# Retiming the weight-quantisation pipeline: new per-stage slab tables, earlier slab loads, and the matching order of work on all engines

A Trainium2 kernel in raw Bass, reviewed for correctness before it was run.

## The reference

~~~python
import numpy as np
import jax
import jax.numpy as jnp
def _softmax(x, axis=-1):
    return jax.nn.softmax(x, axis=axis)
def _gelu(x):
    return jax.nn.gelu(x, approximate=True)
def _silu(x):
    return jax.nn.silu(x)
def _sigmoid(x):
    return jax.nn.sigmoid(x)
def _layernorm(x, axis=-1, eps=1e-05):
    m = jnp.mean(x, axis=axis, keepdims=True)
    v = jnp.var(x, axis=axis, keepdims=True)
    return (x - m) / jnp.sqrt(v + eps)
def _scatter_add(tgt, idx, src, axis=0):
    return tgt.at[idx].add(src)
def _segment_sum(src, seg, n):
    return jax.ops.segment_sum(src, seg, n)
kernel_name = 'mk_decoder_preln_d1_seqx_r4_25f238'
def setup_inputs(seed: int=0):
    np.random.seed(seed)
    _w = jnp.asarray
    def _rec_inputs():
        import jax
        import jax.numpy as jnp
        _rk = jax.random.key(seed)
        x = -0.000125 + 0.9999 * jax.random.normal(jax.random.fold_in(_rk, 1), (16, 128, 512), jnp.float32)
        _lenS = 128 - jax.random.randint(jax.random.fold_in(_rk, 7), (16,), 0, max(1, 128 // 4) + 1, jnp.int32)
        _lenS2 = 128 - jax.random.randint(jax.random.fold_in(_rk, 8), (16,), 0, max(1, 128 // 4) + 1, jnp.int32)
        _ctx_2048P = jax.random.normal(jax.random.fold_in(_rk, 11), (16, 16, 512), jnp.float32)
        _ctx_2048c = jax.random.dirichlet(jax.random.fold_in(_rk, 511), 0.3 * jnp.ones((16,), jnp.float32), (16, 128))
        _ctx_2048t = jnp.einsum('bsk,bkd->bsd', _ctx_2048c, _ctx_2048P)
        _ctx_2048t = _ctx_2048t * jax.lax.rsqrt(jnp.mean(jnp.square(_ctx_2048t)) + 1e-12) * 0.953939
        ctx_2048 = -0.000514642 + 1.00011 * (_ctx_2048t + 0.3 * jax.random.normal(jax.random.fold_in(_rk, 611), (16, 128, 512), jnp.float32))
        _validS = jnp.arange(128)[None, :] < _lenS[:, None]
        _validS2 = jnp.arange(128)[None, :] < _lenS2[:, None]
        _causal = jnp.tril(jnp.ones((128, 128), dtype=bool))
        mask_BxS2_bk0 = jnp.logical_not(jnp.broadcast_to(_validS2[:, :], (16, 128)))
        return (x, ctx_2048, mask_BxS2_bk0)
    x, ctx_2048, mask_BxS2_bk0 = _rec_inputs()
    def _L0_attn_setup():
        import jax, jax.numpy as jnp
        import numpy as np
        import math
        B, S, D, H = (4, 512, 512, 16)
        HD = D // H
        def _alibi_slopes(n_heads):
            return jnp.asarray([2.0 ** (-8.0 / n_heads * (h + 1)) for h in range(n_heads)], dtype=jnp.float32)
        key = jax.random.key(seed)
        ks = jax.random.split(key, 10)
        w = lambda k: jax.random.normal(k, (D, D), dtype=jnp.float32) * 0.02
        b = lambda k: jax.random.normal(k, (D,), dtype=jnp.float32) * 0.01
        return {'hidden_states': jax.random.normal(ks[0], (B, S, D), dtype=jnp.float32), 'Wq': w(ks[1]), 'bq': b(ks[2]), 'Wk': w(ks[3]), 'bk': b(ks[4]), 'Wv': w(ks[5]), 'bv': b(ks[6]), 'Wo': w(ks[7]), 'bo': b(ks[8]), 'alibi_slopes': _alibi_slopes(H)}
    _L0_attn_all = _L0_attn_setup()
    _L0_attn_in = {k: v for k, v in _L0_attn_all.items() if k in ('Wq', 'bq', 'Wk', 'bk', 'Wv', 'bv', 'Wo', 'bo', 'alibi_slopes')}
    del _L0_attn_all
    def _L0_xattn_setup():
        import jax, jax.numpy as jnp
        import numpy as np
        key = jax.random.key(seed)
        k1, k2, k3 = jax.random.split(key, 3)
        B, S, D, M = (8, 512, 512, 128)
        hidden_states = jax.random.normal(k1, (B, S, D), dtype=jnp.float32)
        memory_tokens = jax.random.normal(k2, (B, M, D), dtype=jnp.float32)
        memory_mask = jax.random.randint(k3, (B, M), 0, 2).astype(jnp.bool_)
        return {'hidden_states': hidden_states, 'memory_tokens': memory_tokens, 'memory_mask': memory_mask}
    _L0_xattn_all = _L0_xattn_setup()
    _L0_xattn_in = {k: v for k, v in _L0_xattn_all.items() if k in ()}
    del _L0_xattn_all
    def _L0_ffn_setup():
        import jax, jax.numpy as jnp
        import numpy as np
        B, S, H, I = (1, 64, 512, 1536)
        def _quantized_matmul(x, w, scale):
            wq = w.astype(jnp.float8_e4m3fn).astype(x.dtype)
            y = jnp.einsum('bsi,io->bso', x, wq)
            return y * scale
        key = jax.random.key(seed)
        ks = jax.random.split(key, 7)
        return {'x': jax.random.normal(ks[0], (B, S, H), dtype=jnp.float32), 'gate_w': jax.random.normal(ks[1], (H, I), dtype=jnp.float32) * 0.02, 'up_w': jax.random.normal(ks[2], (H, I), dtype=jnp.float32) * 0.02, 'down_w': jax.random.normal(ks[3], (I, H), dtype=jnp.float32) * 0.02, 'gate_scale': jax.random.uniform(ks[4], (I,), dtype=jnp.float32, minval=0.5, maxval=1.5), 'up_scale': jax.random.uniform(ks[5], (I,), dtype=jnp.float32, minval=0.5, maxval=1.5), 'down_scale': jax.random.uniform(ks[6], (H,), dtype=jnp.float32, minval=0.5, maxval=1.5)}
    _L0_ffn_all = _L0_ffn_setup()
    _L0_ffn_in = {k: v for k, v in _L0_ffn_all.items() if k in ('gate_w', 'up_w', 'down_w', 'gate_scale', 'up_scale', 'down_scale')}
    del _L0_ffn_all
    return {'x': x, 'ctx_2048': ctx_2048, 'mask_BxS2_bk0': mask_BxS2_bk0, 'L0_attn_Wq': _L0_attn_in['Wq'], 'L0_attn_bq': _L0_attn_in['bq'], 'L0_attn_Wk': _L0_attn_in['Wk'], 'L0_attn_bk': _L0_attn_in['bk'], 'L0_attn_Wv': _L0_attn_in['Wv'], 'L0_attn_bv': _L0_attn_in['bv'], 'L0_attn_Wo': _L0_attn_in['Wo'], 'L0_attn_bo': _L0_attn_in['bo'], 'L0_attn_alibi_slopes': _L0_attn_in['alibi_slopes'], 'L0_ffn_gate_w': _L0_ffn_in['gate_w'], 'L0_ffn_up_w': _L0_ffn_in['up_w'], 'L0_ffn_down_w': _L0_ffn_in['down_w'], 'L0_ffn_gate_scale': _L0_ffn_in['gate_scale'], 'L0_ffn_up_scale': _L0_ffn_in['up_scale'], 'L0_ffn_down_scale': _L0_ffn_in['down_scale']}
def reference(x, ctx_2048, mask_BxS2_bk0, L0_attn_Wq, L0_attn_bq, L0_attn_Wk, L0_attn_bk, L0_attn_Wv, L0_attn_bv, L0_attn_Wo, L0_attn_bo, L0_attn_alibi_slopes, L0_ffn_gate_w, L0_ffn_up_w, L0_ffn_down_w, L0_ffn_gate_scale, L0_ffn_up_scale, L0_ffn_down_scale):
    import jax
    import jax.numpy as jnp
    def _L0_attn_ref(hidden_states, Wq, bq, Wk, bk, Wv, bv, Wo, bo, alibi_slopes):
        import jax, jax.numpy as jnp
        import numpy as np
        import math
        B, S, D, H = (4, 512, 512, 16)
        HD = D // H
        def _alibi_slopes(n_heads):
            return jnp.asarray([2.0 ** (-8.0 / n_heads * (h + 1)) for h in range(n_heads)], dtype=jnp.float32)
        Bn, t, _ = hidden_states.shape
        split = lambda x: x.reshape(Bn, t, H, HD).transpose(0, 2, 1, 3)
        q = split(hidden_states @ Wq.T + bq)
        k = split(hidden_states @ Wk.T + bk)
        v = split(hidden_states @ Wv.T + bv)
        scores = jnp.einsum('bhsd,bhtd->bhst', q, k)
        pos = jnp.arange(t)
        rel = (pos[None, :] - pos[:, None]).astype(scores.dtype)
        bias = alibi_slopes[:, None, None] * rel
        scores = (scores + bias[None]) / math.sqrt(HD)
        scores = 30.0 * jnp.tanh(scores / 30.0)
        causal = pos[:, None] >= pos[None, :]
        scores = jnp.where(causal[None, None], scores, -jnp.inf)
        probs = jax.nn.softmax(scores, axis=-1)
        ctx = jnp.einsum('bhst,bhtd->bhsd', probs, v)
        ctx = ctx.transpose(0, 2, 1, 3).reshape(Bn, t, D)
        return ctx @ Wo.T + bo
    def _L0_xattn_ref(hidden_states, memory_tokens, memory_mask):
        import jax, jax.numpy as jnp
        import numpy as np
        B, S, D = hidden_states.shape
        scale = 1.0 / jnp.sqrt(jnp.asarray(D, hidden_states.dtype))
        scores = jnp.einsum('bsd,bmd->bsm', hidden_states, memory_tokens) * scale
        neg_inf = jnp.asarray(-1e+30, scores.dtype)
        scores = jnp.where(memory_mask[:, None, :], scores, neg_inf)
        attn = jax.nn.softmax(scores, axis=-1)
        readout = jnp.einsum('bsm,bmd->bsd', attn, memory_tokens)
        valid_b = jnp.any(memory_mask, axis=-1)
        out = jnp.where(valid_b[:, None, None], readout, jnp.zeros_like(readout))
        return out
    def _L0_ffn_ref(x, gate_w, up_w, down_w, gate_scale, up_scale, down_scale):
        import jax, jax.numpy as jnp
        import numpy as np
        B, S, H, I = (1, 64, 512, 1536)
        def _quantized_matmul(x, w, scale):
            wq = w.astype(jnp.float8_e4m3fn).astype(x.dtype)
            y = jnp.einsum('bsi,io->bso', x, wq)
            return y * scale
        gate = jax.nn.silu(_quantized_matmul(x, gate_w, gate_scale))
        up = _quantized_matmul(x, up_w, up_scale)
        fuse = gate * up
        return _quantized_matmul(fuse, down_w, down_scale)
    x = x + _L0_attn_ref(_layernorm(x, axis=-1), L0_attn_Wq, L0_attn_bq, L0_attn_Wk, L0_attn_bk, L0_attn_Wv, L0_attn_bv, L0_attn_Wo, L0_attn_bo, L0_attn_alibi_slopes)
    x = x + _L0_xattn_ref(_layernorm(x, axis=-1), ctx_2048, mask_BxS2_bk0)
    x = x + _L0_ffn_ref(_layernorm(x, axis=-1), L0_ffn_gate_w, L0_ffn_up_w, L0_ffn_down_w, L0_ffn_gate_scale, L0_ffn_up_scale, L0_ffn_down_scale)
    return x
_drawn_inputs = setup_inputs
def setup_inputs(seed=0):
    import zlib
    import numpy as np
    out = dict(_drawn_inputs(seed))
    spreads = {}
    factors = {'L0_attn_Wq': 7.435,
     'L0_attn_bq': 53.141,
     'L0_attn_Wk': 7.128,
     'L0_attn_bk': 64.0,
     'L0_attn_bv': 8.0,
     'L0_attn_bo': 6.472,
     'L0_attn_alibi_slopes': 4.259}
    for name, (base, spread) in spreads.items():
        noise = np.random.default_rng([zlib.crc32(name.encode()), seed]).standard_normal(out[name].shape)
        drawn = base * np.exp(spread * noise) if base else spread * noise
        out[name] = jnp.asarray(drawn.astype(out[name].dtype))
    for name, factor in factors.items():
        out[name] = (out[name] * factor).astype(out[name].dtype)
    return out
~~~

## The kernel before

This version passed the check below.

Parts that the change does not touch are left out, as marked.

~~~python
from contextlib import ExitStack
import concourse.bass as bass
from concourse import mybir
B, S, D, H, F = 16, 128, 512, 16, 1536
HD = D // H
P = 128
KT = D // P
GT = 4
G = B // GT
TG = GT * S
HG = H // 4
FT = F // P
EPS = 1e-5
CAP = 30.0
X_SCALE = float(D) ** -0.5
NEG = 1e30
UNBOUNDED = 3e38
EXPONENT_BITS = 0x7F800000
MIN_NORMAL = 2.0 ** -6
ROUNDER = 1.5 * 2.0 ** 20
OVERFLOWS = 2.0 ** 128 / 464.0
ALU = mybir.AluOpType
ACT = mybir.ActivationFunctionType
AX = mybir.AxisListType
F32 = mybir.dt.float32
F32R = mybir.dt.float32r
U32 = mybir.dt.uint32
I32 = mybir.dt.int32
U8 = mybir.dt.uint8
Q_BANK, K_BANK, S_BANK, C_BANK, E_BANK = 0, 1, 2, 6, 7
T2_BANK, RO_BANK, XS_BANK, PT_BANK = 2, 3, 4, 5
F_BANK = 5
Q_BUFS = 6
SLABS = 3 * FT
GU_SLABS = 2 * FT
PLACES = (4, 5, 10, 11, 0, 1, 6, 7, 2, 3, 8, 9)
DOWN_FIRST = 8
ROUNDED = ((0, 2, 1, 2), (4, 4, 0, 2)) + ((4, 3, 0, 2),) * (G - 2)
FLAGGED = ((0, 0, 1, 1), (4, 5, 0, 2)) + ((3, 5, 0, 2),) * (G - 2)
PREPARED = ((2, 1, 1, 2), (4, 4, 0, 2)) + ((4, 3, 0, 2),) * (G - 2)
FIRST, REST, ALL = slice(0, P), slice(P, D), slice(0, D)
W_PARTS = ((0, FIRST), (1, FIRST), (0, REST), (1, REST), (2, ALL), (3, ALL))
V_PART, WO_PART = 4, 5
def slabs_at(table, g, hg):
    first = sum(map(sum, table[:g])) + sum(table[g][:hg])
    return range(first, first + table[g][hg])
def slabs_after(table):
    return range(sum(map(sum, table)), SLABS)
def build(nc, x, memT, mem, mask, wT, small, bo, gate_w, up_w, down_w, down_s, out):
    quantized = nc.dram_tensor("quantized", [SLABS, P, 512], F32).ap()
    with ExitStack() as ctx:
        def sb(name, shape, dt, where=ctx):
            return where.enter_context(nc.sbuf_tensor(name, shape, dt))
        def sem(name):
            return ctx.enter_context(nc.semaphore(name))
        bank = [ctx.enter_context(nc.psum_tensor(f"bank{n}", [P, 512], F32)) for n in range(8)]
        x_res = sb("x_res", [P, B, D], F32)
        xn2 = sb("xn2", [P, GT, D], F32)
        identity = sb("identity", [P, P], F32)
        bn = [sb(f"bn{n}", [P, GT, 6], F32) for n in range(2)]
        mv = [sb(f"mv{n}", [P, GT, 2], F32) for n in range(2)]
        var_eps = [sb(f"var_eps{n}", [P, GT], F32) for n in range(2)]
        rstd = [sb(f"rstd{n}", [P, GT], F32) for n in range(2)]
        minus_half = sb("minus_half", [P, GT], F32)
        shift = sb("shift", [P, GT], F32)
        bv_hi = sb("bv_hi", [P, KT], F32R)
        bv_lo = sb("bv_lo", [P, KT], F32R)
        small_c = sb("small_c", [P, 4 * HG + 2 * FT], F32)
        bq_c, bk_c, bv_c, slope_p = (small_c[:, n * HG:(n + 1) * HG] for n in range(4))
        gate_c, up_c = (small_c[:, 4 * HG + n * FT:4 * HG + (n + 1) * FT] for n in range(2))
        half_gate = sb("half_gate", [P, FT], F32)
        fuse_c = sb("fuse_c", [P, FT], F32)
        ones = sb("ones", [P, P], F32)
        sums_to = sb("sums_to", [P, GT, HD], F32)
        rec = sb("rec", [P, S], F32)
        flags = sb("flags", [P, GU_SLABS], F32)
        flag = sb("flag", [P, 1], F32)
        valid = sb("valid", [P, GT], F32)
        x_bias = sb("x_bias", [P, 2], F32)
        x_den = sb("x_den", [P, 2], F32)
        x_rec = sb("x_rec", [P, 2], F32)
        x_w = sb("x_w", [P, 2], F32)
        part_i = sb("part_i", [P, 1], I32)
        bits_i = sb("bits_i", [P, 2], I32)
        odd = sb("odd", [P, 2], F32)
# ... lines 86 to 93 left out
        R_WO, R_XT, R_CT, R_END = 12288, 16384, 20480, 24576
# ... lines 95 to 107 left out
        with att:
# ... lines 109 to 116 left out
            ctxT = sb("ctxT", [P, TG], F32, att)
            q_w = sb("q_w", [P, Q_BUFS, 512], F32, att)
            q_m = sb("q_m", [P, 2, 512], F32, att)
            q_j = sb("q_j", [P, 2, 512], F32, att)
# ... lines 121 to 139 left out
        x_group_loaded = [sem(f"x_group_loaded{g}") for g in range(G)]
        raw_loaded = [sem(f"raw_loaded{n}") for n in range(len(W_PARTS))]
        small_loaded, bo_loaded, mask_loaded = sem("small_loaded"), sem("bo_loaded"), sem("mask_loaded")
        first_rstd = sem("first_rstd")
# ... lines 144 to 161 left out
        xs_ready, xs_exped, xs_weight = sem("xs_ready"), sem("xs_exped"), sem("xs_weight")
        q_loaded = [sem(f"q_loaded{n}") for n in range(Q_BUFS)]
        q_stored = [sem(f"q_stored{n}") for n in range(Q_BUFS)]
        q_step, q_prepared, q_sum, q_rounded = sem("q_step"), sem("q_prepared"), sem("q_sum"), sem("q_rounded")
        q_over, q_flag, q_flagged, flag_summed = sem("q_over"), sem("q_flag"), sem("q_flagged"), sem("flag_summed")
# ... lines 167 to 190 left out
        def stored(n):
            return q_stored[n % Q_BUFS], 16 * (n // Q_BUFS + 1)
        def lane_two(g):
            return G - 1 + g
        block = ctx.enter_context(nc.Block())
        @block.tensor
        def _(pe):
# ... lines 198 to 207 left out
            def products(dst, pairs):
                for n, (stationary, moving) in enumerate(pairs):
                    ins = pe.matmul(dst, stationary, moving, start=(n == 0), stop=(n == len(pairs) - 1))
                return ins
            def turn_x(g, i, b):
# ... lines 213 to 215 left out
            def v_proj(g, i, b):
                wait_drained(pe, ("N", g, i))
                if g == 0:
                    pe.wait_ge(w_lo_made, V_PART + 1)
                dst, done = take(("V", g, i), b)
                t = slice(i * S, (i + 1) * S)
# ... lines 222 to 224 left out
            def wo_proj(g, i, b):
                pe.wait_ge(ctx_lo, (g + 1) * HG)
                if g == 0:
                    pe.wait_ge(w_lo_made, WO_PART + 1)
                dst, done = take(("WO", g, i), b)
                t = slice(i * S, (i + 1) * S)
# ... lines 231 to 259 left out
            def scores(g, hg):
                dst = [take(("S", g, hg, j), S_BANK + j) for j in range(4)]
                if g == 0 and hg == 0:
                    pe.wait_ge(bias_made, 2 * HG)
                for j in range(4):
# ... lines 265 to 329 left out
                    products(dst[:], [(gu_w[:, PLACES[f], w, k], part[:, k]) for k in range(KT) for part in x3[g]])\
                        .then_inc(done, 1)
            def turn_x3(g, i, b):
                dst, done = take(("T3", g, i), b)
                pe.wait_ge(xn_ready[1], lane_two(g) * GT + i + 1)
                transposes(dst, xn2[:, i, :]).then_inc(done, 1)
            def down(g, i, b, first=0, last=FT):
                if first == 0:
                    take(("D", g, i), b)
                dst, done = bank[b], filled[b]
                t = slice(i * S, (i + 1) * S)
                for f in range(first, last):
                    if i == 0:
                        pe.wait_ge(f_lo_ready, g * FT + f + 1)
                    if g == 0 and i == 0 and f in (0, DOWN_FIRST):
                        pe.wait_ge(down_loaded if f == 0 else down_late_loaded, 16)
                    for n, part in enumerate((f_hi, f_lo)):
                        ins = pe.matmul(dst[:], part[:, f, t], down_q[:, f], start=(f + n == 0), stop=(f + n == FT))
                if last == FT:
                    ins.then_inc(done, 1)
            def bias_through():
                pe.wait_ge(bv_split, 2)
                pe.wait_ge(w_lo_made, WO_PART + 1)
                dst, done = take(("BO",), PT_BANK)
                products(dst[:], [(part[:, k:k + 1].to_broadcast([P, P]), w[:, k]) for k in range(KT)
                                  for part, w in ((bv_hi, wo_hi), (bv_hi, wo_lo), (bv_lo, wo_hi))]).then_inc(done, 1)
            def flag_sum():
                dst, done = take(("F",), F_BANK)
                pe.wait_ge(flag_summed, 1)
                pe.matmul(dst[:, 0:1], ones[:], flag[:], start=True, stop=True).then_inc(done, 1)
            pe.wait_ge(identity_made, 1)
            for i in range(GT):
                turn_x(0, i, S_BANK + i)
            first_qk("Q")
            first_qk("K")
            for g in range(G):
                scores(g, 0)
                qk_proj("Q", g, 1)
                if g >= 2:
                    cross(g - 2, 2)
                qk_proj("K", g, 1)
                if g >= 2:
                    cross(g - 2, 3)
                for i in range(GT):
                    v_proj(g, i, (C_BANK, E_BANK, Q_BANK, K_BANK)[i])
                    if g == 0 and i == 1:
                        bias_through()
                    if g >= 2 and i != 2:
                        cross(g - 2, (4, 5, None, 6)[i], RO_BANK if i < 3 else Q_BANK)
                context(g, 0)
                scores(g, 1)
                qk_proj("Q", g, 2)
                qk_proj("K", g, 2)
                if g:
                    for i in range(GT):
                        wo_proj(g - 1, i, (C_BANK, E_BANK, Q_BANK, K_BANK)[i])
                context(g, 1)
                scores(g, 2)
                qk_proj("Q", g, 3)
                qk_proj("K", g, 3)
                for i in range(GT):
                    turn_x(g + 1, i, (S_BANK, S_BANK + 1, K_BANK, Q_BANK)[i])
                if g == G - 1:
                    flag_sum()
                context(g, 2)
                scores(g, 3)
                if g < G - 1:
                    qk_proj("Q", g + 1, 0)
                    if g:
                        cross(g - 1, 0)
                    qk_proj("K", g + 1, 0)
                    if g:
                        cross(g - 1, 1)
                    context(g, 3)
            gate_up(0, 0, (0, 1))
            cross(G - 2, 0)
            gate_up(0, 1, (PT_BANK, RO_BANK))
            context(G - 1, 3)
            cross(G - 2, 1)
            for f in range(2, FT):
                pair = ((0, 1), (6, 7))[f % 2]
                gate_up(0, f, pair[::-1] if 4 <= f < 8 else pair)
                if f < 7:
                    cross(G - 2, f)
                else:
                    cross(G - 1, f - 7)
                if 3 <= f < 7:
                    wo_proj(G - 1, f - 3, (6, 0)[f % 2])
            for g in range(G):
                if g:
                    for f in range(FT):
# ... lines 421 to 437 left out
        def _(sp):
            x_t = x.rearrange("b s d -> s b d")
            def weights(n):
                m, cols = W_PARTS[n]
                sp.dma_start(raw[m].rearrange("p (k n) -> p k n", k=KT)[:, :, cols],
                             wT[m].rearrange("(k p) n -> p k n", p=P)[:, :, cols]).then_inc(raw_loaded[n], 16)
            for i in range(GT):
                sp.dma_start(x_res[:, i, :], x_t[:, i, :]).then_inc(x_first_loaded[i], 16)
            sp.dma_start(small_c[:], small).then_inc(small_loaded, 16)
            weights(0)
            weights(1)
            weights(2)
            weights(3)
            weights(V_PART)
            sp.dma_start(bo_b[:], bo.partition_broadcast(P)).then_inc(bo_loaded, 16)
            weights(WO_PART)
            sp.dma_start(mask_u8[:].rearrange("p b s -> p (b s)"), mask.partition_broadcast(P)).then_inc(mask_loaded, 16)
            def load_slab(n):
                if n >= SLABS:
                    return
                dst = q_w[:, n % Q_BUFS, :]
                if n >= Q_BUFS:
                    sp.wait_ge(*stored(n - Q_BUFS))
                    sp.wait_ge(q_over, n - Q_BUFS + 1)
                if n < GU_SLABS:
                    src = (gate_w, up_w)[n % 2].rearrange("(k p) (f m) -> f p k m", p=P, m=P)[n // 2]
                    sp.dma_start(dst.rearrange("p (k m) -> p k m", k=KT), src).then_inc(q_loaded[n % Q_BUFS], 16)
                else:
                    src = down_w.rearrange("(f p) n -> f p n", p=P)[n - GU_SLABS]
                    sp.dma_start(dst, src).then_inc(q_loaded[n % Q_BUFS], 16)
            def store_slab(n):
                wait_rounded(sp, n)
                sp.dma_start(quantized[n], q_w[:, n % Q_BUFS, :]).then_inc(q_stored[n % Q_BUFS], 16)
            def load_memT(g, i):
                if g:
                    wait_filled(sp, ("XS", g - 1, i))
                else:
                    sp.wait_ge(w_lo_made, WO_PART + 1)
                sp.dma_start(memT_sb[:, i], memT[g * GT + i].rearrange("(k p) m -> p k m", p=P)).then_inc(memT_loaded[i], 16)
            def load_mem(g, i):
                if g:
                    wait_filled(sp, ("RO", g - 1, i))
                sp.dma_start(mem_sb[:, i, :], mem[g * GT + i]).then_inc(mem_loaded[i], 16)
            def load_gate_up(f):
                for n in (2 * f, 2 * f + 1):
                    sp.wait_ge(*stored(n))
                sp.dma_start(gu_w[:, PLACES[f]].rearrange("p w k n -> p w (k n)").bitcast(F32),
                             quantized[2 * f:2 * f + 2].rearrange("w p n -> p w n")).then_inc(gu_loaded[f], 16)
            for m in range(G - 1):
                sp.wait_ge(w_lo_made, m + 3)
                sp.dma_start(x_res[:, GT * (m + 1):GT * (m + 2), :], x_t[:, GT * (m + 1):GT * (m + 2), :])\
                    .then_inc(x_group_loaded[m + 1], 16)
            for n in range(Q_BUFS):
                load_slab(n)
            def slab_steps(slabs):
                for n in slabs:
                    store_slab(n)
                    load_slab(n + Q_BUFS)
            for g in range(G):
                for hg in range(HG):
                    slabs = slabs_at(ROUNDED, g, hg)
                    if hg == 0 and g == G - 1:
                        slab_steps(slabs[:2])
                        slabs = slabs[2:]
                        wait_filled(sp, ("V", g, GT - 1))
                        for f in range(4):
                            load_gate_up(f)
                    if hg == (0 if g == G - 1 else 1) and g:
                        for i in range(GT):
                            load_memT(g - 1, i)
                        for i in range(GT):
                            load_mem(g - 1, i)
                    if g == G - 1 and hg == 3:
                        wait_filled(sp, ("K", g, HG - 1))
                        for f in range(4, FT):
                            load_gate_up(f)
                    slab_steps(slabs)
            slab_steps(slabs_after(ROUNDED))
            for i in range(GT):
                load_memT(G - 1, i)
            for i in range(GT):
                load_mem(G - 1, i)
            for n in range(SLABS - Q_BUFS, SLABS):
                sp.wait_ge(*stored(n))
            wait_filled(sp, ("WO", G - 1, GT - 1))
            sp.dma_start(down_q[:, 0:DOWN_FIRST].bitcast(F32),
                         quantized[GU_SLABS:GU_SLABS + DOWN_FIRST].rearrange("f p n -> p f n")).then_inc(down_loaded, 16)
            wait_filled(sp, ("XS", G - 1, GT - 1))
            sp.dma_start(down_c[:], down_s.partition_broadcast(P)).then_inc(down_c_loaded, 16)
            wait_filled(sp, ("U", 0, FT - 1))
            sp.dma_start(down_q[:, DOWN_FIRST:].bitcast(F32),
                         quantized[GU_SLABS + DOWN_FIRST:].rearrange("f p n -> p f n")).then_inc(down_late_loaded, 16)
            for t in range(B):
                sp.wait_ge(y_ready, t + 1)
                sp.dma_start(out[t], y_sb[:, t % 2, :]).then_inc(y_stored[t % 2], 16)
            sp.wait_ge(y_stored[0], 16 * B // 2)
            sp.wait_ge(y_stored[1], 16 * B // 2)
        @block.gpsimd
        def _(pool):
# ... lines 537 to 560 left out
            def causal(g, hg):
                for j in range(4):
                    pool.wait_ge(exped, (g * HG + hg) * 4 + j + 1)
                    pool.affine_select(out=probs[:, j], in_=probs[:, j], compare_op=ALU.is_ge, fill=0.0,
                                       base=0, pattern=[[0, GT], [1, S]], channel_multiplier=-1).then_inc(masked, 1)
            def round_slabs(slabs):
                for n in slabs:
                    w, m = q_w[:, n % Q_BUFS, :], q_m[:, n % 2, :]
                    pool.wait_ge(q_prepared, n + 1)
                    pool.tensor_tensor(w, w, m, ALU.add).then_inc(q_sum, 1)
                    pool.wait_ge(q_sum, n + 1)
                    pool.tensor_tensor(w, w, m, ALU.subtract).then_inc(q_rounded, 1)
            def flag_slabs(slabs):
                for n in slabs:
                    if n >= GU_SLABS:
                        w = q_w[:, n % Q_BUFS, :]
                        pool.wait_ge(q_flag, n + 1)
                        pool.tensor_tensor(w, w, q_j[:, n % 2, :], ALU.add).then_inc(q_flagged, 1)
            def add_bo(g, i):
                pool.wait_ge(xn_ready[0], (g + 1) * GT)
                if g == 0:
                    wait_drained(pool, ("BO",))
                pool.tensor_tensor(token_tile(g, i), token_tile(g, i), bo_b[:], ALU.add).then_inc(bo_added, 1)
            pool.wait_ge(bits_cast, 1)
            pool.tensor_scalar(even[:], odd[:], -1.0, 1.0, ALU.mult, ALU.add).then_inc(slope_step, 1)
            pool.tensor_scalar(minus_odd[:], odd[:, 0:1], -1.0, 1.0, ALU.mult, ALU.mult).then_inc(slope_step, 1)
            for i in range(GT):
                pool.wait_ge(eps_added[0], i + 1)
                pool.tensor_tensor(rstd[0][:, i:i + 1], var_eps[0][:, i:i + 1], minus_half[:, i:i + 1], ALU.pow)\
                    .then_inc(first_rstd, 1)
            pool.wait_ge(small_loaded, 16)
            pool.tensor_scalar(slope_hi[:], slope_p[:], 1.0, 1.0, ALU.mult, ALU.mult).then_inc(slope_step, 1)
            pool.wait_ge(slope_step, 3)
            pool.tensor_tensor(slope_lo[:], slope_p[:], slope_hi[:].bitcast(F32), ALU.subtract).then_inc(slope_step, 1)
            pool.tensor_scalar(slope_part[:], slope_hi[:].bitcast(F32), even[:, 1:2], 1.0, ALU.mult, ALU.mult)\
                .then_inc(slope_step, 1)
            pool.wait_ge(slope_step, 5)
            pool.tensor_scalar(slope_lo[:], slope_lo[:], odd[:, 1:2], 1.0, ALU.mult, ALU.mult).then_inc(slope_step, 1)
            pool.wait_ge(slope_step, 6)
            pool.tensor_tensor(slope_part[:], slope_part[:], slope_lo[:], ALU.add).then_inc(slope_step, 1)
            pool.wait_ge(slope_step, 7)
            pool.tensor_scalar(in_left[:], slope_part[:], odd[:, 0:1], 1.0, ALU.mult, ALU.mult).then_inc(slope_step, 1)
            pool.tensor_scalar(in_right[:], slope_part[:], even[:, 0:1], 1.0, ALU.mult, ALU.mult).then_inc(slope_step, 1)
            for g in range(G):
                slabs = slabs_at(ROUNDED, g, 0)
                if g:
                    round_slabs(slabs[:1])
                causal(g, 0)
                if g:
                    low_part(g - 1, 3)
                    norm_scale(0, g + 1)
                    for i in range(2):
                        add_bo(g, i)
                    round_slabs(slabs[1:])
                else:
                    for i in range(GT):
                        add_bo(g, i)
                    round_slabs(slabs)
                flag_slabs(slabs_at(FLAGGED, g, 0))
                slabs = slabs_at(ROUNDED, g, 1)
                if g:
                    round_slabs(slabs[:1])
                else:
                    norm_scale(0, g + 1)
                causal(g, 1)
                if g == 0:
                    low_part(g, 0)
                    round_slabs(slabs)
                else:
                    for i in range(2, GT):
                        add_bo(g, i)
                    round_slabs(slabs[1:])
                flag_slabs(slabs_at(FLAGGED, g, 1))
                if g:
                    low_part(g, 0)
                if g:
                    norm_scale(1, g - 1)
                slabs = slabs_at(ROUNDED, g, 2)
                if g:
                    round_slabs(slabs[:1])
                causal(g, 2)
                low_part(g, 1)
                round_slabs(slabs[1:] if g else slabs)
                flag_slabs(slabs_at(FLAGGED, g, 2))
                slabs = slabs_at(ROUNDED, g, 3)
                if g:
                    round_slabs(slabs[:1])
                causal(g, 3)
                low_part(g, 2)
                round_slabs(slabs[1:] if g else slabs)
                flag_slabs(slabs_at(FLAGGED, g, 3))
            def ffn_low(g, f):
                pool.wait_ge(f_hi_ready, g * FT + f + 1)
                pool.tensor_tensor(f_lo[:, f, :], fused[:, f % 2, :], f_hi[:, f, :].bitcast(F32),
                                   ALU.subtract).then_inc(f_lo_ready, 1)
            late, flagged = slabs_after(ROUNDED), slabs_after(FLAGGED)
            ffn_low(0, 0)
            low_part(G - 1, 3)
            ffn_low(0, 1)
            round_slabs(late[:1])
            for f in range(2, FT):
                ffn_low(0, f)
                round_slabs(late[f - 1:f])
                flag_slabs(flagged[f - 2:f - 1])
                if f == 6:
# ... lines 666 to 668 left out
            for g in range(1, G):
                for f in range(FT):
                    ffn_low(g, f)
                    if f == 6 and g < G - 1:
                        norm_scale(1, lane_two(g + 1))
        @block.scalar
        def _(act):
            def weight_high(n):
                m, cols = W_PARTS[n]
                act.wait_ge(raw_loaded[n], 16)
                dst = w_hi[:, m] if m < 3 else wo_hi
# ... lines 680 to 706 left out
            def context_high(g, hg):
                if g and hg == 0:
                    wait_filled(act, ("WO", g - 1, GT - 1))
                wait_drained(act, ("C", g, hg))
                act.activation(cT_hi[:, hg, :], ctxT[:], ACT.Copy).then_inc(ctx_hi, 1)
            def flag_slabs(slabs):
                for n in slabs:
                    w, over = q_w[:, n % Q_BUFS, :], q_j[:, n % 2, :]
                    act.wait_ge(q_rounded, n + 1)
                    if n - 2 >= GU_SLABS:
# ... lines 717 to 751 left out
            k_out(0, 0)
            weight_high(V_PART)
            for g in range(G):
                flagged = slabs_at(FLAGGED, g, 0)
                for j in range(4):
                    tanh(g, 0, j)
# ... lines 758 to 769 left out
                else:
                    weight_high(WO_PART)
                for i in range(GT):
                    if i < 3:
                        v_out(g, i)
                        if g >= 2 and i < 2:
                            cross(g - 2, 4 + i)
                        flag_slabs(flagged[i:i + 1 if i < 2 else None])
# ... lines 778 to 787 left out
                else:
                    norm_apply(g + 1)
                flag_slabs(slabs_at(FLAGGED, g, 1))
                if g:
                    context_high(g, 0)
# ... lines 793 to 799 left out
                for i in range(GT):
                    x_high(g + 1, i)
                flag_slabs(slabs_at(FLAGGED, g, 2))
                if g < G - 1:
                    for j in range(4):
# ... lines 805 to 813 left out
                    context_high(g, 2)
                    flag_slabs(slabs_at(FLAGGED, g, 3))
            def x3_high(g):
                for i in range(GT):
# ... lines 818 to 823 left out
            def high(g, f):
                wait_drained(act, ("U", g, f))
                if g == 0 and f == 1:
                    act.wait_ge(bo_added, B)
                if g == 0 and f == 2:
                    wait_filled(act, ("C", G - 1, HG - 1))
                if g == 0 and f == 6:
                    act.wait_ge(ctx_lo, G * HG)
                    for n in range(SLABS - Q_BUFS, SLABS):
                        act.wait_ge(*stored(n))
                if g == 0 and f == FT - 1:
                    wait_filled(act, ("XS", G - 1, GT - 1))
                act.activation(f_hi[:, f, :], fused[:, f % 2, :], ACT.Copy).then_inc(f_hi_ready, 1)
            late = slabs_after(FLAGGED)
            act.wait_ge(fuse_c_made, 3)
            for j in range(4):
# ... lines 840 to 848 left out
            gate(0, 1)
            flag_slabs(slabs_at(FLAGGED, G - 1, 3))
            high(0, 1)
            cross(G - 2, 1)
# ... lines 853 to 873 left out
        def _(dve):
# ... lines 875 to 928 left out
            def cross(g, k):
# ... lines 930 to 942 left out
                if 0 <= k - 1 < GT:
# ... lines 944 to 950 left out
                    dve.tensor_reduce(x_bias[:, n:n + 1], x_sc[:, n, :], AX.X, ALU.max, negate=True)\
                        .then_inc(xs_ready, 1)
            def prepare_slabs(slabs):
                for n in slabs:
                    w, m = q_w[:, n % Q_BUFS, :], q_m[:, n % 2, :]
                    dve.wait_ge(q_loaded[n % Q_BUFS], 16 * (n // Q_BUFS + 1))
                    if n > 1:
                        dve.wait_ge(q_rounded, n - 1)
                    dve.tensor_scalar(m.bitcast(U32), w.bitcast(U32), EXPONENT_BITS, None, ALU.bitwise_and).then_inc(q_step, 1)
                    dve.wait_ge(q_step, n + 1)
                    dve.tensor_scalar(m, m, MIN_NORMAL, ROUNDER, ALU.max, ALU.mult).then_inc(q_prepared, 1)
            def weight_low(n):
                m, cols = W_PARTS[n]
                dve.wait_ge(w_hi_made, n + 1)
                hi, lo = (w_hi[:, m], w_lo[:, m]) if m < 3 else (wo_hi, wo_lo)
                dve.tensor_tensor(lo[:, :, cols], raw[m].rearrange("p (k n) -> p k n", k=KT)[:, :, cols],
                                  hi[:, :, cols].bitcast(F32), ALU.subtract).then_inc(w_lo_made, 1)
            dve.wait_ge(part_made, 1)
            dve.tensor_scalar(bits_i[:, 0:1], part_i[:], 1, None, ALU.bitwise_and).then_inc(bits_made, 1)
            dve.tensor_scalar(bits_i[:, 1:2], part_i[:], 2, 1, ALU.bitwise_and, ALU.logical_shift_right).then_inc(bits_made, 1)
            dve.wait_ge(bits_made, 2)
            dve.tensor_copy(odd[:], bits_i[:]).then_inc(bits_cast, 1)
            def first_shift(i):
                dve.wait_ge(first_rstd, i + 1)
                dve.tensor_scalar(shift[:, i:i + 1], mv[0][:, i, 0:1], rstd[0][:, i:i + 1], -1.0, ALU.mult, ALU.mult)\
                    .then_inc(shift_made, 1)
            for i in range(GT):
                dve.wait_ge(x_first_loaded[i], 16)
                norm_stats(0, 0, i, token_tile(0, i))
                dve.wait_ge(bn_done[0], i + 1)
                dve.bn_aggr(mv[0][:, i, :], bn[0][:, i, :]).then_inc(var_ready[0], 1)
                dve.wait_ge(var_ready[0], i + 1)
                dve.tensor_scalar(var_eps[0][:, i:i + 1], mv[0][:, i, 1:2], EPS, None, ALU.add).then_inc(eps_added[0], 1)
                if 1 <= i < 3:
                    first_shift(i - 1)
            dve.wait_ge(xn_ready[0], 2)
            for i in range(2, GT):
                dve.wait_ge(first_rstd, i + 1)
                dve.tensor_scalar(xn1[:, i, :], token_tile(0, i), mv[0][:, i, 0:1], rstd[0][:, i:i + 1],
                                  ALU.subtract, ALU.mult).then_inc(xn_ready[0], 1)
            x_low(0, 0)
            x_low(0, 1)
            weight_low(0)
            x_low(0, 2)
            x_low(0, 3)
            weight_low(1)
            dve.wait_ge(slope_step, 9)
            dve.wait_ge(place_made, 1)
            for hg in range(HG):
                dve.tensor_scalar(bias_l[:, hg, :], place_n[:], even[:, 0:1], in_left[:, hg:hg + 1], ALU.mult, ALU.add)\
                    .then_inc(bias_made, 1)
                dve.tensor_scalar(bias_r[:, hg, :], place_n[:], minus_odd[:], in_right[:, hg:hg + 1], ALU.mult, ALU.add)\
                    .then_inc(bias_made, 1)
            for n in range(2, len(W_PARTS)):
                weight_low(n)
            dve.wait_ge(small_loaded, 16)
            dve.tensor_scalar(half_gate[:], gate_c[:], 0.5, None, ALU.mult).then_inc(fuse_c_made, 1)
            dve.tensor_tensor(fuse_c[:], gate_c[:], up_c[:], ALU.mult).then_inc(fuse_c_made, 1)
            dve.tensor_copy(bv_hi[:], bv_c[:]).then_inc(bv_split, 1)
            dve.wait_ge(bv_split, 1)
            dve.tensor_tensor(bv_lo[:], bv_c[:], bv_hi[:].bitcast(F32), ALU.subtract).then_inc(bv_split, 1)
            dve.wait_ge(fuse_c_made, 2)
            dve.tensor_scalar(fuse_c[:], fuse_c[:], 0.5, None, ALU.mult).then_inc(fuse_c_made, 1)
            def next_stats(g):
                if g < G:
                    dve.wait_ge(x_group_loaded[g], 16)
                for i in range(GT):
                    norm_stats(0, g, i, token_tile(g % G, i))
                norm_moments(0, g)
            for g in range(G):
                if g:
                    normalize_context(g - 1, 3)
                slabs = slabs_at(PREPARED, g, 0)
                if g >= 2:
                    cross(g - 2, 2)
                    prepare_slabs(slabs[:1])
                    cross(g - 2, 3)
                    prepare_slabs(slabs[1:2])
                    cross(g - 2, 4)
                    prepare_slabs(slabs[2:3])
                    cross(g - 2, 5)
                    prepare_slabs(slabs[3:])
                    cross(g - 2, 6)
                else:
                    if g == 0:
                        next_stats(1)
                        bias_out()
                    prepare_slabs(slabs)
                if g:
                    masks(g - 1)
                normalize_context(g, 0)
                slabs = slabs_at(PREPARED, g, 1)
                if g == 0:
                    norm_apply(0, 1, 1)
                else:
                    norm_shift(g + 1)
                prepare_slabs(slabs[:1])
                if g:
                    wo_out(g - 1, 0)
                    prepare_slabs(slabs[1:2])
                    wo_out(g - 1, 1)
                    prepare_slabs(slabs[2:])
                    wo_out(g - 1, 2)
                    wo_out(g - 1, 3)
                    norm_moments(1, g - 1)
                if g == G - 1:
                    dve.wait_ge(q_flag, GU_SLABS)
                    dve.tensor_reduce(flag[:], flags[:], AX.X, ALU.add).then_inc(flag_summed, 1)
                normalize_context(g, 1)
                if g:
                    norm_apply(1, g - 1, g - 1)
                prepare_slabs(slabs_at(PREPARED, g, 2))
                if g == G - 1:
                    src = wait_filled(dve, ("F",))
                    dve.tensor_tensor(fuse_c[:], fuse_c[:], src[:, 0:1].to_broadcast([P, FT]), ALU.add)\
                        .then_inc(drain_sem(("F",)), 1)
                    wait_drained(dve, ("F",))
                for i in range(GT):
                    x_low(g + 1, i)
                normalize_context(g, 2)
                slabs = slabs_at(PREPARED, g, 3)
                prepare_slabs(slabs[:1])
                if g < G - 1:
                    next_stats(g + 2)
                    if g:
                        cross(g - 1, 1)
                prepare_slabs(slabs[1:])
            def x3_low(g):
                for i in range(GT):
                    b, _ = seat["T3", g, i]
                    dve.wait_ge(x3_hi_ready, (g - 1) * GT + i + 1)
                    dve.tensor_tensor(cT_lo[:, :, i * S:(i + 1) * S], bank[b][:].rearrange("p (k s) -> p k s", k=KT),
                                      cT_hi[:, :, i * S:(i + 1) * S].bitcast(F32), ALU.subtract)\
                        .then_inc(drain_sem(("T3", g, i)), 1)
            def fuse(g, f):
                at = g * FT + f
                gates, _ = seat["G", g, f]
                dve.wait_ge(tanh_ready, at + 1)
                dve.scalar_tensor_tensor(silu2[:, f % 2, :], tanh_g[:, f % 2, :], 1.0, bank[gates][:], ALU.add, ALU.mult)\
                    .then_inc(drain_sem(("G", g, f)), 1)
                wait_drained(dve, ("G", g, f))
                ups = wait_filled(dve, ("U", g, f))
                if at >= 2:
# ... lines 1094 to 1096 left out
            def y_out(g):
                for i in range(GT):
# ... lines 1099 to 1106 left out
                    dve.tensor_tensor(y_sb[:, t % 2, :], y_sb[:, t % 2, :], token_tile(g, i), ALU.add).then_inc(y_ready, 1)
            late = slabs_after(PREPARED)
            fuse(0, 0)
            fuse(0, 1)
            normalize_context(G - 1, 3)
            cross(G - 2, 1)
            for f in range(2, FT):
# ... lines 1114 to 1118 left out
                if 3 <= f < 7:
                    wo_out(G - 1, f - 3)
                prepare_slabs(late[f - 2:f - 1])
                if f == 6:
                    norm_moments(1, G - 1)
# ... lines 1124 to 1151 left out
def kernel(**inputs):
# ... lines 1153 to 1174 left out
    args = [nc.dram_tensor(k, v.shape, mybir.dt.from_np(v.dtype), kind="ExternalInput").ap()
            for k, v in arrays.items()]
    out = nc.dram_tensor("out", (B, S, D), F32, kind="ExternalOutput").ap()
# ... lines 1178 to 1181 left out
~~~

## The change

The kernel rounds 36 weight slabs to fp8 precision in the background of the attention phase. This change starts that work earlier. The first six slab loads are issued before the remaining x groups, four slabs are rounded in the first stage instead of none, and the later stages carry fewer. To make room, the low part of the output-projection weight, the folded bias product and the first `add_bo` calls move slightly later.

~~~diff
--- before.py
+++ after.py
@@ -34,11 +34,11 @@
 SLABS = 3 * FT
 GU_SLABS = 2 * FT
 PLACES = (4, 5, 10, 11, 0, 1, 6, 7, 2, 3, 8, 9)
 DOWN_FIRST = 8
-ROUNDED = ((0, 2, 1, 2), (4, 4, 0, 2)) + ((4, 3, 0, 2),) * (G - 2)
-FLAGGED = ((0, 0, 1, 1), (4, 5, 0, 2)) + ((3, 5, 0, 2),) * (G - 2)
-PREPARED = ((2, 1, 1, 2), (4, 4, 0, 2)) + ((4, 3, 0, 2),) * (G - 2)
+ROUNDED = ((4, 1, 1, 2), (4, 4, 0, 2), (3, 3, 0, 2), (2, 3, 0, 2))
+FLAGGED = ((2, 1, 1, 2), (4, 4, 0, 2), (3, 3, 0, 2), (2, 4, 0, 2))
+PREPARED = ((4, 2, 1, 2), (4, 4, 0, 2), (3, 3, 0, 2), (2, 3, 0, 2))
 FIRST, REST, ALL = slice(0, P), slice(P, D), slice(0, D)
 W_PARTS = ((0, FIRST), (1, FIRST), (0, REST), (1, REST), (2, ALL), (3, ALL))
 V_PART, WO_PART = 4, 5
 def slabs_at(table, g, hg):
@@ -371,9 +371,9 @@
                 if g >= 2:
                     cross(g - 2, 3)
                 for i in range(GT):
                     v_proj(g, i, (C_BANK, E_BANK, Q_BANK, K_BANK)[i])
-                    if g == 0 and i == 1:
+                    if g == 0 and i == 2:
                         bias_through()
                     if g >= 2 and i != 2:
                         cross(g - 2, (4, 5, None, 6)[i], RO_BANK if i < 3 else Q_BANK)
                 context(g, 0)
@@ -482,14 +482,14 @@
                 for n in (2 * f, 2 * f + 1):
                     sp.wait_ge(*stored(n))
                 sp.dma_start(gu_w[:, PLACES[f]].rearrange("p w k n -> p w (k n)").bitcast(F32),
                              quantized[2 * f:2 * f + 2].rearrange("w p n -> p w n")).then_inc(gu_loaded[f], 16)
+            for n in range(Q_BUFS):
+                load_slab(n)
             for m in range(G - 1):
                 sp.wait_ge(w_lo_made, m + 3)
                 sp.dma_start(x_res[:, GT * (m + 1):GT * (m + 2), :], x_t[:, GT * (m + 1):GT * (m + 2), :])\
                     .then_inc(x_group_loaded[m + 1], 16)
-            for n in range(Q_BUFS):
-                load_slab(n)
             def slab_steps(slabs):
                 for n in slabs:
                     store_slab(n)
                     load_slab(n + Q_BUFS)
@@ -612,11 +612,11 @@
                     for i in range(2):
                         add_bo(g, i)
                     round_slabs(slabs[1:])
                 else:
+                    round_slabs(slabs)
                     for i in range(GT):
                         add_bo(g, i)
-                    round_slabs(slabs)
                 flag_slabs(slabs_at(FLAGGED, g, 0))
                 slabs = slabs_at(ROUNDED, g, 1)
                 if g:
                     round_slabs(slabs[:1])
@@ -1000,9 +1000,9 @@
                 dve.tensor_scalar(bias_l[:, hg, :], place_n[:], even[:, 0:1], in_left[:, hg:hg + 1], ALU.mult, ALU.add)\
                     .then_inc(bias_made, 1)
                 dve.tensor_scalar(bias_r[:, hg, :], place_n[:], minus_odd[:], in_right[:, hg:hg + 1], ALU.mult, ALU.add)\
                     .then_inc(bias_made, 1)
-            for n in range(2, len(W_PARTS)):
+            for n in range(2, V_PART + 1):
                 weight_low(n)
             dve.wait_ge(small_loaded, 16)
             dve.tensor_scalar(half_gate[:], gate_c[:], 0.5, None, ALU.mult).then_inc(fuse_c_made, 1)
             dve.tensor_tensor(fuse_c[:], gate_c[:], up_c[:], ALU.mult).then_inc(fuse_c_made, 1)
@@ -1031,22 +1031,25 @@
                     cross(g - 2, 5)
                     prepare_slabs(slabs[3:])
                     cross(g - 2, 6)
                 else:
+                    prepare_slabs(slabs[:2])
+                    if g == 0:
+                        weight_low(WO_PART)
+                    prepare_slabs(slabs[2:])
                     if g == 0:
                         next_stats(1)
                         bias_out()
-                    prepare_slabs(slabs)
                 if g:
                     masks(g - 1)
                 normalize_context(g, 0)
                 slabs = slabs_at(PREPARED, g, 1)
                 if g == 0:
                     norm_apply(0, 1, 1)
+                    prepare_slabs(slabs)
                 else:
                     norm_shift(g + 1)
-                prepare_slabs(slabs[:1])
-                if g:
+                    prepare_slabs(slabs[:1])
                     wo_out(g - 1, 0)
                     prepare_slabs(slabs[1:2])
                     wo_out(g - 1, 1)
                     prepare_slabs(slabs[2:])
~~~

## The check

The check is the build for the chip, then a run in the instruction-level simulator with its race detector on. The run must end, and the outputs must be finite and agree with the reference within bounds. The ways it can end:

A. it passes
B. a data race: two accesses to the same memory (SBUF, PSUM or DRAM) that nothing orders, a PSUM bank conflict among them
C. a semaphore race: a wait that different increments can meet, or an increment or clear that is not ordered with a wait and can change what the wait sees
D. deadlock or hang: instructions wait on each other for ever, whether the build finds the cycle, the simulator stops, or the run times out
E. NaN or inf turns up in an output or on the way
F. wrong values: finite, but they differ from the reference by more than the check allows
G. a read of memory that was never written or still holds another tile's data, or an access out of bounds
H. the build refuses the kernel: no space, an operand or instruction that the hardware rules do not allow, or a check of the builder such as low-precision accumulation
I. the chip stops the program with an error

## The review, before the run

The main risk is a wait cycle: four in-order engines share slab counters, and the tables decide where each one blocks.

**Table sums.**
- ROUNDED is 8+10+8+7 = 33, so slabs 33–35 are late.
- PREPARED is 9+10+8+7 = 34, so 34–35 are late.
- FLAGGED is 6+10+8+8 = 32, so 32–35 are late, one more than before.
- Every slice pattern covers its range: `[:2]`/`[2:]`, `[:1]`/`[1:2]`/`[2:]`, and `slabs[:2]` for SP at g=3.

**Stage (0,0).**
- DVE prepares 0 and 1 with no Pool dependency, because `if n > 1` guards the wait. It then runs `weight_low(WO_PART)`, which needs ACT's `weight_high(WO_PART)`.
- Preparing 2 and 3 needs slabs 0 and 1 rounded. Pool does that right after `causal(0, 0)`.
- `round_slabs` now precedes `add_bo`, so rounding does not wait on BO. ACT's flags of 0 and 1 inside the `v_out` loop therefore cannot close a cycle through `bias_through`.
- `bias_through` waits for `w_lo_made` 6, now reached inside the group loop. Nothing DVE does before that point needs PE work after BO.
- Bank 5 keeps its order S(0,0,3), BO, S(0,1,3).

**Deferred sixth `w_lo_made`.** V needs 5 and the x groups need 3, 4 and 5. `load_memT`, `wo_proj` and `bias_through` need 6. All stay reachable.

**Slab loads.** Load n needs `stored(n-6)` and `q_over >= n-5`.
- Slab 8, prepared in (0,3), needs flag 2 from ACT (0,1).
- Slab 12, prepared in (1,0), needs flag 6, which ACT gives after `v_out(1,0)`. PE and ACT reach that without DVE's later work.
- Slab 16, prepared in (1,1), needs flag 10, which comes before `context_high(1,0)`.
- Slab 24, prepared in (2,1), needs flag 18 from ACT (2,0).

**Flags against rounding.**
- At (0,3), flag 5 needs Pool's (0,2) round, which sits behind `low_part(0,1)`. The ordered `ctx_hi` count puts `context_high(0,1)` before `context_high(0,2)`, which precedes this flag.
- At (1,0), flag 9 is the second slab Pool rounds there, behind `low_part(0,3)`. The old table had that pattern at (3,0) with slab 25, and it ran.

**SP in group 3.**
- Stores 24 and 25 now sit at (2,3) and wait for Pool's flags at (3,0).
- Stores 26 and 27 come before `load_gate_up(0..3)` and `load_memT(2)`, and wait for Pool's flags at (3,1). Those need slab 30 prepared, whose load follows store 24. None needs memT(2) or gate weights, which PE first uses after its group loop.
- Store 30 waits for the flag at (3,3), which ACT issues after `gate(0, 1)`. That gate uses places already loaded by then. `gate_up(0, 4)` starts later but does not deadlock.

**Tail.**
- Pool flags 32–35 at f=2..5.
- `high(0, 6)` waits for stores 30–35. The last flag is at f=5, assuming ACT's hidden loop mirrors Pool's `flagged[f - 2:f - 1]`. The visible f=1 order, flags before `high(0, 1)`, supports that.

**Buffer reuse.**
- `q_m` is protected by `q_rounded >= n-1`. ACT's test on `n - 2` covers Pool's reads of `q_j`, and `stored` plus `q_over` cover `q_w`.
- Each slab semaphore has one DMA in flight, because load n+6 follows store n. The Trainium skill's DMA page (Bandwidth & Descriptors) requires the full 16 increments before data counts as landed, and all these waits use multiples of 16.

**Early loads into `q_w`.** They used to follow `w_lo_made >= 5`. That wait matches raw weights 0–2 sharing space with x groups 1–3, and the x loads keep it. `q_w` has its own allocation, so first writes need no wait unless hidden setup scratch overlaps it.

**Numerics and flag sum.** The arithmetic is unchanged. The flag reduction still waits for `q_flag` 24, reached at (2,3).

**Least trusted place:** the group-3 and tail handshake among SP stores, Pool flags and ACT's partly hidden late flag loop. Next is the unguarded early `q_w` load.

Chances: A 85%, B 4%, C 1%, D 7%, E 0.5%, F 1%, G 0.5%, H 0.5%, I 0.5%.

Forecast: A.

## The result

The version passed the check.

## An earlier try

An earlier version of this change deadlocked:

~~~text
DeadlockException: Deadlock detected!
simulate(): machine quiescent with 36 timeline(s) still parked — deadlock:
  core 0 I-3974: parked on SemWait { wait: SyncWait { sync_type: semaphore, id: 195, ant_name: Some("q_over"), wait_mode: sem_ge_imm, wait_value: Some(5), wait_reg: None }, receive_overhead_ns: 0 }
  core 0 I-4360: parked on SemWait { wait: SyncWait { sync_type: semaphore, id: 192, ant_name: Some("q_prepared"), wait_mode: sem_ge_imm, wait_value: Some(6), wait_reg: None }, receive_overhead_ns: 35 }
  core 0 I-4362: parked on DeviceAcquire { device: Engine { engine: Pool, component: WAIT_STAGE }, role: OTHER, parts: DeviceParts { mask: 65535, mode: 0 } }
  core 0 I-4364: parked on DeviceAcquire { device: Engine { engine: Pool, component: WAIT_STAGE }, role: OTHER, parts: DeviceParts { mask: 65535, mode: 0 } }
  core 0 I-4366: parked on DeviceAcquire { device: Engine { engine: Pool, component: WAIT_STAGE }, role: OTHER, parts: DeviceParts { mask: 65535, mode: 0 } }
  core 0 I-4368: parked on DeviceAcquire { device: Engine { engine: Pool, component: WAIT_STAGE }, role: OTHER, parts: DeviceParts { mask: 65535, mode: 0 } }
[cut]
~~~

From that version to this one:

~~~diff
--- before.py
+++ after.py
@@ -30,19 +30,19 @@
 Q_BANK, K_BANK, S_BANK, C_BANK, E_BANK = 0, 1, 2, 6, 7
 T2_BANK, RO_BANK, XS_BANK, PT_BANK = 2, 3, 4, 5
 F_BANK = 5
 Q_BUFS = 6
 SLABS = 3 * FT
 GU_SLABS = 2 * FT
 PLACES = (4, 5, 10, 11, 0, 1, 6, 7, 2, 3, 8, 9)
 DOWN_FIRST = 8
 ROUNDED = ((4, 1, 1, 2), (4, 4, 0, 2), (3, 3, 0, 2), (2, 3, 0, 2))
-FLAGGED = ((2, 1, 1, 2), (4, 5, 0, 2), (2, 5, 0, 2), (2, 4, 0, 1))
+FLAGGED = ((2, 1, 1, 2), (4, 4, 0, 2), (3, 3, 0, 2), (2, 4, 0, 2))
 PREPARED = ((4, 2, 1, 2), (4, 4, 0, 2), (3, 3, 0, 2), (2, 3, 0, 2))
 FIRST, REST, ALL = slice(0, P), slice(P, D), slice(0, D)
 W_PARTS = ((0, FIRST), (1, FIRST), (0, REST), (1, REST), (2, ALL), (3, ALL))
 V_PART, WO_PART = 4, 5
 def slabs_at(table, g, hg):
     first = sum(map(sum, table[:g])) + sum(table[g][:hg])
     return range(first, first + table[g][hg])
 def slabs_after(table):
     return range(sum(map(sum, table)), SLABS)
@@ -1039,22 +1039,22 @@
                     if g == 0:
                         next_stats(1)
                         bias_out()
                 if g:
                     masks(g - 1)
                 normalize_context(g, 0)
                 slabs = slabs_at(PREPARED, g, 1)
                 if g == 0:
                     norm_apply(0, 1, 1)
+                    prepare_slabs(slabs)
                 else:
                     norm_shift(g + 1)
-                prepare_slabs(slabs[:1])
-                if g:
+                    prepare_slabs(slabs[:1])
                     wo_out(g - 1, 0)
                     prepare_slabs(slabs[1:2])
                     wo_out(g - 1, 1)
                     prepare_slabs(slabs[2:])
                     wo_out(g - 1, 2)
                     wo_out(g - 1, 3)
                     norm_moments(1, g - 1)
                 if g == G - 1:
                     dve.wait_ge(q_flag, GU_SLABS)
~~~

## Which parts matter

Each of these was run through the same check:

- the change without its part at lines 38 to 40 (from `ROUNDED = ((0, 2, 1, 2), (4, 4, 0, 2)) + ((4, 3, 0, 2),) * (G - 2)`) of the kernel before: passed the check
- the change without its part at lines 375 to 486 (from `if g == 0 and i == 1:`) of the kernel before: deadlocked ("DeadlockException: Deadlock detected! / simulate(): machine quiescent with 30 timeline(s) still parked — deadlock: /   core 0 I-204: parked on SemWait { wait: SyncWait { sync_type: semaphore, id: 128, ant_name: Some("w_lo_made"), wait_mode: sem_ge_imm, wait_value: Some(6), wait_reg: None }, receive_overhead_ns: 12 }")
- the change without its part at lines 490 to 491 (from `for n in range(Q_BUFS):`) of the kernel before: failed with a data race ("RaceCondition: Single-core race (core 0) / WRITE(q_w) without proper synchronization with prior op READ(q_w) which is DVE instruction #42, but this WRITE is only synchronized with DVE instructions through #36. The current op is SDMA packets on HWDGE queue of SP (qSPDynamicHW) engines 0,1,2,3,4,5,6,7,8,9,10,11,12,13,14,15 (#22 on engine 0). / Prior Instruction I-5820 : DVE TensorScalarPtr wait:S[q_loaded0]>=16 out=[dt.uint32@q_m_set:[[1024, 128], [1, 512]]] in=[dt.uint32@q_w_set:[[3072, 128], [1, 512]], 2139095040] op0=AluOpType.bitwise_and reverse0=False")

## Why

The pass rests on each slab number being loaded, prepared, rounded and flagged exactly once, in an order where no in-order engine waits for its own later work.

**Preparation in stage (0,1).** `PREPARED` now gives group 0 the counts (4, 2, 1, 2), so stage (0,1) holds slabs 4 and 5. The final code runs `prepare_slabs(slabs)` under `if g == 0:`.

The earlier try ran `prepare_slabs(slabs[:1])` for every group and the remaining slices only under `if g:`. In code order, DVE prepared slab 4 at (0,1), skipped slab 5, and came next to slab 6 at (0,2). Pool rounded slab 4 at (0,1) and came to slab 5 at (0,2). `pool.wait_ge(q_prepared, n + 1)` with n = 5 is the parked wait for 6.

DVE cannot supply that count. With slabs 0–4 and 6, `q_step` reaches 6, while `dve.wait_ge(q_step, n + 1)` for slab 6 asks for 7. The parked `q_over` wait for 5 matches `sp.wait_ge(q_over, n - Q_BUFS + 1)` with n = 10. The old table had one slab at (0,1), so the same slice covered it.

**Initial loads.** Two left-out runs show that the first six loads must occur exactly once.
- Without the part at lines 375 to 486, the early loop is absent and the later one is still deleted. The only remaining call is `load_slab(n + Q_BUFS)`, after `store_slab(n)`, so slab 0 never arrives. DVE stops in `prepare_slabs(slabs[:2])`, which stands before `weight_low(WO_PART)`, and `w_lo_made` stays at 5. The printed wait for 6 is PE's `bias_through`: PE cannot reach `wo_proj` first, and SP is held at store 0 before any `load_memT`.
- Without the deletion at lines 490 to 491, both loops run. The second has no wait, because `if n >= Q_BUFS:` guards only reuse. It overwrote a `q_w` slot that DVE's `bitwise_and` had read, and the race detector stopped there.

In the final version the six loads have no wait, so they put no semaphore wait ahead of the x groups. The x groups keep their waits for 3, 4 and 5. In the passing run the race detector reported nothing that collides with these early writes.

**Rounding before `add_bo` in stage (0,0).** DVE prepares slabs 0 and 1 freely, then needs `q_rounded` at 1 and 2 for slabs 2 and 3, and only then reaches `bias_out`. Pool's first `add_bo` waits for BO to be drained. Rounding slabs 0 and 1 must therefore precede that loop. In the old Pool order, Pool would wait for `bias_out` while DVE, standing before `bias_out`, waited for Pool's rounding. That slip was not run.

**The deferred low part.** `for n in range(2, V_PART + 1)` still brings `w_lo_made` to 5, enough for V and all x groups. Beyond the fifth, the sixth increment needs from outside DVE only two loaded slabs and ACT's `weight_high(WO_PART)`.

**Slot reuse.** Load n+6 follows store n and waits for `stored(n)` and `q_over`. `q_m` is held by `dve.wait_ge(q_rounded, n - 1)`. The table sums, 33 rounded, 32 flagged and 34 prepared, leave tails that the f loops, and Pool's `round_slabs(late[:1])` just before its loop, take up.

**Not settled.** With the old tables the rest of the change also passed, so the tables are not needed for correctness. The earlier try also had other `FLAGGED` entries. Its group 0 entry was the same, and the stall is explained within group 0, so whether the later entries would have hung is not run. Moving `bias_through` to i == 2 was only reverted together with the early loads, so its own effect is not run.

## On a chip

The pass does not show that the earlier rounding saves time on a chip: the SBUF page of the Trainium skill says that of a GpSimd instruction and a VectorE instruction in a 2-port mode, the one that starts first holds the shared port pair and the other blocks, and here Pool rounds while DVE prepares with `tensor_scalar`, which can enter such a mode. Whether Pool's fp32 add and subtract round on silicon as they do in the simulator rests on nothing shown.

## The review in hindsight

The forecast was right. The deciding step was the stage (0,0) trace: "Preparing 2 and 3 needs slabs 0 and 1 rounded. Pool does that right after `causal(0, 0)`", together with the note that rounding no longer waits on BO. That rules out a new cycle which the larger first stage could have created.

One step was thin. "Every slice pattern covers its range" lists `[:1]`/`[1:2]`/`[2:]`, which are the second stage's slices, but those now run only for g > 0. What covers slabs 4 and 5 in group 0 is the separate `prepare_slabs(slabs)` under `if g == 0:`, and the review does not mention it. The claim is true, yet this is exactly where the earlier try skipped slab 5.

The review put its least trust in the group 3 and tail handshake. The only stall shown for a full version came in group 0, where a count changed from 1 to 2 under a branch. Its second doubt, the early `q_w` load, was closed by the passing run.

## What to carry to other kernels

When a table of counts changes, walk every consumer branch, the first trip's special case included, and check that its slices cover the new count: one skipped slab hung the earlier try. A counter compared with an item number, such as `q_step` against n + 1, stays one short after a skipped item. When an unguarded first load is moved, check that it happens exactly once: with none the kernel deadlocked, and with two it raced.
